# A change to a kernel

A Trainium2 kernel in raw Bass. Each change is traced through the code before it is run; then its result is given, and at the end why.

## The inputs

The reference program's inputs, by name, type and shape:

~~~text
x: float32 [4, 256, 256]
ctx_512: float32 [4, 256, 64]
L0_xattn_W0: float32 [8, 64, 32]
L0_xattn_a_self0: float32 [8, 32]
L0_xattn_a_neigh0: float32 [8, 32]
L0_xattn_b0: float32 [8, 32]
L0_xattn_W1: float32 [8, 256, 32]
L0_xattn_a_self1: float32 [8, 32]
L0_xattn_a_neigh1: float32 [8, 32]
L0_xattn_b1: float32 [8, 32]
L0_ffn_w_router: float32 [256, 8]
L0_ffn_w_gate: float32 [8, 256, 512]
L0_ffn_w_up: float32 [8, 256, 512]
L0_ffn_w_down: float32 [8, 512, 256]
L1_xattn_Wq: float32 [64, 64]
L1_xattn_Wk: float32 [64, 64]
L1_xattn_gamma_raw: float32 []
L1_ffn_ln1_w: float32 [256]
L1_ffn_ln2_w: float32 [256]
L1_ffn_Wq: float32 [256, 4096]
L1_ffn_Wk: float32 [256, 512]
L1_ffn_Wv: float32 [256, 512]
L1_ffn_Wo: float32 [4096, 256]
L1_ffn_Wr: float32 [256, 32]
L1_ffn_expert_bias: float32 [32]
L1_ffn_Wg: float32 [32, 256, 128]
L1_ffn_Wu: float32 [32, 256, 128]
L1_ffn_Wd: float32 [32, 128, 256]
L1_ffn_Wsg: float32 [256, 128]
L1_ffn_Wsu: float32 [256, 128]
L1_ffn_Wsd: float32 [128, 256]
~~~

## The kernel

This version passes the check below. Parts that the changes do not touch are left out, as marked.

~~~python
from contextlib import ExitStack
import numpy as np
import concourse.bass as bass
from concourse import mybir
P = 128
B, N, D = 4, 256, 256
T = B * N // P
NT = N // P
HC = D // P
FC = 64
GH, GO = 8, 32
E0, I0, K0 = 8, 512, 2
# ... lines 13 to 15 left out
REP = NH // KV
EPS = 1e-5
MASK = 1e10
NEG = 0.2
ROW = 32
TR = ROW + 2 * GH
QUAD = 4
RING = 6
O_RING = 6
SLOTS = B * N * K0
TILES = (SLOTS + E0 * (P - 1)) // P
# ... lines 27 to 33 stand in the diff
I32 = mybir.dt.int32
ALU = mybir.AluOpType
ACT = mybir.ActivationFunctionType
X = mybir.AxisListType.X
def split_product(pe, out, lhs, rhs, first, last):
    pe.matmul(out, lhs[0], rhs[0], start=first, stop=False)
    pe.matmul(out, lhs[0], rhs[1], start=False, stop=False)
    return pe.matmul(out, lhs[1], rhs[0], start=False, stop=last)
def bcast(ap, where, count):
    return ap.unsqueeze(where).to_broadcast(
        list(ap.shape[:where]) + [count] + list(ap.shape[where:]))
# ... lines 45 to 47 left out
    def link(self, ins):
        self.n += 1
        ins.then_inc(self.sem, 1)
        self.eng.wait_ge(self.sem, self.n)
# ... lines 52 to 65 left out
def build(nc, x, ctxT, W0, W1, a_self0, a_neigh0, a_self1, a_neigh1, b01,
          w_router, w_gate, w_up, w_down, WqT, WkT, gamma, ln1, ln2, Wq, Wk, Wv, Wo, Wr, ebias,
          Wg, Wu, Wd, ident_in, ind_in, rope_q, rope_k, causal_in, before_in, out):
    with ExitStack() as ctx:
        def sb(name, shape, dt=F32):
            return ctx.enter_context(nc.sbuf_tensor(name, shape, dt))
        def sem(name):
            return ctx.enter_context(nc.semaphore(name))
        bank = [ctx.enter_context(nc.psum_tensor(f"bank{i}", [P, 512], F32)) for i in range(8)]
        xs = sb("xs", [P, T, D])
        actT = sb("actT", [P, HC, B * N])
        norm = sb("norm", [P, T, D])
# ... lines 78 to 89 left out
        sq = sb("sq", [P, D])
# ... lines 91 to 106 left out
        wr0 = sb("wr0", [P, HC, E0])
# ... lines 108 to 112 left out
        flat = lambda a: a[:].rearrange("p a n -> p (a n)")
        adj = flat(norm).rearrange("p (a u n) -> p a u n", a=B, u=NT)
        h1T = flat(actT).rearrange("p (a c n) -> p a c n", a=B, c=HC)
        feat = (rq, rk)
        avec1 = flat(kv)[:, 0:2 * D].rearrange("p (a n) -> p a n", a=2)
        wa_tmp1 = flat(kv)[:, 2 * D:6 * D].rearrange("p (a n) -> p a n", a=4)
        hgT = flat(norm)[:, 0:2 * I0].rearrange("p (a c n) -> p a c n", a=2, c=I0 // P)
        x1T = route[:].rearrange("p a t e -> p (a t e)")[:, 0:2 * HC * N].rearrange("p (a c n) -> p a c n", a=2, c=HC)
        early = ctx.enter_context(ExitStack())
        def sb_early(name, shape, dt=F32):
            return early.enter_context(nc.sbuf_tensor(name, shape, dt))
        first_use = early.enter_context(ExitStack())
        avec = first_use.enter_context(nc.sbuf_tensor("avec", [P, 2, D], F32))
        wa_tmp = first_use.enter_context(nc.sbuf_tensor("wa_tmp", [P, 2, D], F32))
# ... lines 127 to 135 left out
        w0 = sb_early("w0", [FC, D])
        w1 = sb_early("w1", [P, HC, D])
# ... lines 138 to 152 left out
        sb_early("raise", [P, SPARE])
        w_all = sb_early("w_all", [P, E0, 3, GU])
        hot = sb_early("hot", [P, K0 * T, P], BF16)
        early.close()
        wq_g = sb("wq_g", [P, HC, REP * HD])
        wk_g = sb("wk_g", [P, HC, HD])
        wv_g = sb("wv_g", [P, HC, HD])
        sparse = ctx.enter_context(ExitStack())
        def sb_sparse(name, shape, dt=F32):
            return sparse.enter_context(nc.sbuf_tensor(name, shape, dt))
        xg = sb_sparse("xg", [P, 3, D])
        xgT = sb_sparse("xgT", [P, 2, HC, P])
        gact = sb_sparse("gact", [P, 2, I0])
# ... lines 166 to 192 stand in the diff
        parts = ctx.enter_context(ExitStack())
        def sb_parts(name, shape, dt=F32R):
            return parts.enter_context(nc.sbuf_tensor(name, shape, dt))
        gate_r = sb_parts("gate_r", [P, 2, 2, HC, I1])
        up_r = sb_parts("up_r", [P, 2, 2, HC, I1])
        down_r = sb_parts("down_r", [P, 2, 2, I1 // P, D])
        hidT = sb_parts("hidT", [P, 2, 2, I1 // P, 512])
        gate_0 = sb_parts("gate_0", [P, 2, HC, I1])
        up_0 = sb_parts("up_0", [P, 2, HC, I1])
        down_0 = sb_parts("down_0", [P, 2, I1 // P, D])
# ... lines 203 to 208 left out
        def sb_resting(name, shape):
            return resting.enter_context(nc.sbuf_tensor(name, shape, F32))
        sb_resting("below", [P, 2 * O_RING // 3, 512])
        norm_b = sb_resting("norm_b", [P, T // 2, D])
# ... lines 213 to 215 left out
        gathered.enter_context(nc.sbuf_tensor("first_wo", [P, 2, REP, D], F32))
        ytok = gathered.enter_context(nc.sbuf_tensor("ytok", [P, K0, T, D], F32))
        gathered.close()
        wo_r = sb("wo_r", [P, 2, 2, REP, D], F32R)
        rot_c = sb("rot_c", [P, 2, 512])
        rot_s = sb("rot_s", [P, 2, 512])
        qT = flat(norm).rearrange("p (a n) -> p a n", a=4)
        prob = sb("prob", [P, 4, 3 * P])
        pmin = sb("pmin", [P, 4, 2])
        psum_ = sb("psum_", [P, 4, 2])
        pinv = sb("pinv", [P, 4, 2])
        probT = sb("probT", [P, 2, 3 * P])
        norm2 = sb("norm2", [P, T // 2, D])
        ms = sb("ms", [P, T])
        rms = sb("rms", [P, T])
        wo_g = sb("wo_g", [P, REP, D])
        gate_w = sb("gate_w", [P, 2, HC, I1])
# ... lines 233 to 248 stand in the diff
            "st_ready", "col_ready", "col_copied", "feat_ready", "feat_copied", "st_copied", "adj_ready",
            "adj_bias", "z_ready", "z_copied", "z_rest", "z_pool", "z_dve", "edge_done", "alpha_done", "alphaT_ready",
            "alphaT_act", "alphaT_dve", "row_inv", "av_done", "g_norm", "g_max", "g_exps", "g_elu",
            "x1_ready", "x1_added",
            "norm_done", "normT_ready", "normT_copied",
            "aT_ready", "aT_used", "tok_var", "tok_sd", "x3_var", "x3_sd",
            "logit_ready", "rexp_done", "rmax_done", "sq_done", "ms_done", "rms_done", "norm2_done", "norm2T_ready", "x3_added",
            "gu1", "silu1", "hid1", "down1", "acc1", "whi1", "wlo1", "hidf1", "hidh1", "actT_hi", "actT_lo",
            "wqk_hi", "wqk_lo", "wo_hi", "wo_lo",
            "q_ready", "q_swapped", "q_taken", "q_sin", "q_rot",
# ... lines 259 to 262 left out
        mix = {
            1: dict(E=E1 + 1, IC=I1 // P, scale=1.0, wt=wt1, gu=S["gu1"], silu=S["silu1"],
# ... lines 265 to 288 left out
        def z_place(k):
            return bank[2][:, k % 2 * N:k % 2 * N + N]
        def copied_by_dve(k):
            return k % 2 == 1
        Q_BANK, S_BANK, PT_BANK, O_BANK, W_BANK = bank[0:2], bank[2:4], bank[4], bank[5], bank[6:8]
# ... lines 294 to 307 left out
        def turn2_bank(t):
            return (Q_BANK[0], Q_BANK[1], bank[1], bank[3])[t // 2][:, t % 2 * D:t % 2 * D + D]
        def logit_bank(half):
            return (Q_BANK[0] if half == 0 else bank[6])[:, 0:T // 2 * E1].rearrange("p (t e) -> p t e", t=T // 2)
# ... lines 312 to 317 left out
        def turn_bank(t):
            return (W_BANK[t] if t < 2 else bank[2 + t]) if t < 4 else W_BANK[t % 2]
# ... lines 320 to 333 left out
        def _(sp):
# ... lines 335 to 351 left out
            for e in range(E0):
# ... lines 353 to 358 left out
            def load_expert(which, e, par):
# ... lines 360 to 362 left out
                s = expert_in[which][par]
                sel = (lambda w: w[bass.ds(e, 1)].rearrange("e (c p) n -> p (e c) n", p=P))
                sp.dma_start(gate_w[:, par, :, 0:I], sel(g)).then_inc(s, 16)
                sp.dma_start(up_w[:, par, :, 0:I], sel(u)).then_inc(s, 16)
                sp.dma_start(down_w[:, par, 0:m["IC"], :], sel(d)).then_inc(s, 16)
            def load_experts(which):
# ... lines 369 to 372 left out
                with sp.Fori(0, pairs) as i:
                    for par in range(2):
                        e = i * 2 + (2 + par)
                        sp.wait_ge(m["wlo"], e * 3 - 3)
                        sp.sem_inc(S["sp_held"])
                        load_expert(which, e, par)
# ... lines 379 to 389 left out
            def store_graph(b):
                sp.wait_ge(S["norm_done"], NT * b + NT)
                sp.dma_start(x_rows[NT * b * P:(NT * b + NT) * P, :].rearrange("(u p) c -> p u c", p=P),
                             norm[:, NT * b:NT * b + NT, :]).then_inc(S["rows_out"], 16)
            for b in range(B - 1):
                store_graph(b)
            sp.wait_ge(S["x1_added"], B)
            sp.dma_start(before[:], before_in).then_inc(S["before_in"], 16)
            store_graph(B - 1)
            sp.dma_start(rq[:], rope_q).then_inc(S["att_in"], 16)
# ... lines 400 to 413 stand in the diff
                load_queries(g)
                sp.wait_ge(S["wo_lo"], REP // 2 * g)
                load_output(g)
                sp.wait_ge(S["q_ready"], ((2 * g - 1) * JOBS) + 1)
                load_values(g)
            load_experts(1)
            for half in range(2):
                sp.wait_ge(mix[1]["acc"], 4 * E1 + 2 * half + 2)
                sp.dma_start(out.rearrange("b (u p) c -> p (b u) c", p=P)[:, 4 * half:4 * half + 4],
                             xs[:, 4 * half:4 * half + 4, :]).then_inc(S["out_done"], 16)
            sp.wait_ge(S["out_done"], 32)
        @block.tensor
        def _(pe):
            def features_of_sim(half):
                for j in range(2):
                    pe.matmul(bank[4 + 2 * half + j][0:FC, :], wqk[:, j, :], ctx_all[:, 512 * half:512 * half + 512],
                              start=True, stop=True).then_inc(S["qk_ready"], 1)
            def similarity(t):
                pe.wait_ge(S["qk_copied"], 2 if t < 2 else 4)
                if t >= 4:
                    pe.wait_ge(S["sim_copied"], t - 3)
                pe.matmul(bank[4 + t % 4][:, 0:N], qkT[:, 0, t * P:t * P + P],
                          qkT[:, 1, t // NT * N:t // NT * N + N], start=True, stop=True
                          ).then_inc(S["sim_ready"], 1)
            def find_rows():
# ... lines 439 to 445 stand in the diff
                FEAT, MISC, PTB, OB = bank[0], bank[1], bank[3:6], bank[6:8]
                pe.wait_ge(S["wa_done"], 1)
                pe.wait_ge(S["ctx_in"], 16)
                def sources(r):
                    layer, b = divmod(r, B)
                    if layer == 0:
                        return 1, lambda c: ctx_all[:, b * N:b * N + N]
                    return HC, lambda c: h1T[:, b, c, :]
                def prep(r):
                    if r >= B:
# ... lines 456 to 473 left out
                def features(r, nt):
# ... lines 475 to 479 left out
                    for c in range(ks):
                        mm = pe.matmul(FEAT[:, nt * D:nt * D + D], src(c)[:, nt * P:nt * P + P],
# ... lines 482 to 518 left out
                def turn_x1(r):
# ... lines 520 to 523 left out
                    for nt in range(NT):
                        for c in range(HC):
                            mm = pe.transpose(FEAT[:, nt * D + c * P:nt * D + c * P + P],
                                              x1T[:, r % 2, c, nt * P:nt * P + P], ident[:])
                    mm.then_inc(S["x1_ready"], 1)
                def turn_graph(b):
# ... lines 530 to 534 left out
                    for nt in range(NT):
                        for c in range(HC):
                            mm = pe.transpose(MISC[:, nt * D + c * P:nt * D + c * P + P],
                                              norm[:, NT * b + nt, c * P:c * P + P], ident[:])
                    mm.then_inc(S["normT_ready"], NT)
                def route_graph(b):
# ... lines 541 to 544 left out
                    for t in range(NT * b, NT * b + NT):
                        for c in range(HC):
                            mm = pe.matmul(bank[2][:, t * E0:(t + 1) * E0], actT[:, c, t * P:t * P + P],
# ... lines 548 to 578 left out
            GB, UB, DB = bank[0:2], bank[2:4], bank[4:8]
# ... lines 580 to 602 left out
            def down(s, mod):
# ... lines 604 to 612 left out
                for j in range(4):
                    mm = split_product(
                        pe, DB[2 * (mod % 2) + j // 2][:, j % 2 * D:j % 2 * D + D],
# ... lines 616 to 628 left out
            def logits(half):
# ... lines 630 to 632 left out
                for j in range(4):
                    t = 4 * half + j
                    for c in range(HC):
                        mm = pe.matmul(logit_bank(half)[:, j, :], actT[:, c, t * P:t * P + P], wr1[:, c, :],
# ... lines 637 to 652 left out
            def rank_slots():
                pe.wait_ge(S["before_in"], 16)
                pe.wait_ge(S["chosen_done"], 1)
                pe.matmul(bank[3][:, 0:(T + 1) * E0].rearrange("p (t e) -> p t e", e=E0), before[:, 0:P],
                          marks[:].rearrange("p e t -> p t e"), start=True, stop=False)
                pe.wait_ge(S["earlier_done"], 1)
                pe.matmul(bank[3][:, E0:(T + 1) * E0].rearrange("p (t e) -> p t e", e=E0), ones[:],
                          earlier[:].rearrange("p e t -> p t e")[:, 0:T, :], start=False, stop=True
                          ).then_inc(S["count_ready"], 1)
            def sparse_mixture():
                GB, UB, XB, HB, YB = bank[0:2], bank[2:4], bank[4], bank[5], bank[6:8]
                flat_w = w_all[:].rearrange("p e m n -> p (e m n)")
                ats = {}
                def turn_rows(j):
# ... lines 667 to 669 left out
                    for c in range(HC):
                        mm = pe.transpose(XB[:, j % 2 * D + c * P:j % 2 * D + c * P + P], xg[:, j % 3, c * P:c * P + P], ident[:])
                    mm.then_inc(S["xg_turned"], 1)
                def gate(j):
                    ats[j] = pe.value_load(w_at[0:1, j:j + 1], min_val=0, max_val=(E0 - 1) * WROW)
# ... lines 675 to 677 left out
                    for c in range(HC):
                        mm = pe.matmul(GB[j % 2][:], xgT[:, j % 2, c, :], flat_w[:, bass.ds(ats[j] + c * I0, I0)],
                                       start=c == 0, stop=c == HC - 1)
                    mm.then_inc(S["gate_ready"], 1)
                def up(j):
                    if j >= 2:
                        pe.wait_ge(S["hid_done"], j - 1)
                    for c in range(HC):
                        mm = pe.matmul(UB[j % 2][:], xgT[:, j % 2, c, :], flat_w[:, bass.ds(ats[j] + (GU + c * I0), I0)],
# ... lines 687 to 697 left out
                def down(j):
                    pe.wait_ge(S["hgT_copied"], j + 1)
                    if j >= 2:
                        pe.wait_ge(S["y_copied"], j - 1)
                    for c in range(I0 // P):
                        mm = pe.matmul(YB[j % 2][:, 0:D], hgT[:, j % 2, c, :], flat_w[:, bass.ds(ats[j] + (2 * GU + c * D), D)],
                                       start=c == 0, stop=c == I0 // P - 1)
                    mm.then_inc(S["y_ready"], 1)
                pe.wait_ge(S["w_all_in"], 16 * 3 * E0)
                pe.wait_ge(S["owner_done"], 1)
                pe.wait_ge(S["sim_copied"], T - 3)
                turn_rows(0)
                for j in range(TILES + 1):
                    if j < TILES:
# ... lines 712 to 714 left out
                    if j < TILES:
                        up(j)
                    if j + 1 < TILES:
# ... lines 718 to 720 left out
            def symmetric():
                pe.wait_ge(S["sig_kept"], T)
                for t in range(T):
# ... lines 724 to 726 left out
                    for mt in range(NT):
                        mm = pe.transpose(bank[2 + t % 2][:, mt * P:mt * P + P],
# ... lines 729 to 737 left out
            def attention():
                def project(n, blk, i):
# ... lines 740 to 743 left out
                    if i == 0:
                        pe.wait_ge(S["wv_in"], 16 * g + 16)
                        for j in range(4):
# ... lines 747 to 751 left out
                            for c in range(HC):
                                mm = pe.matmul(dst[:, j * HD:j * HD + HD], actT[:, c, t * P:t * P + P], wv_g[:, c, :],
# ... lines 754 to 794 left out
                def project_out(u):
# ... lines 796 to 803 left out
                    for nt in range(NT):
                        mm = split_product(
                            pe, W_BANK[b2][:, nt * D:nt * D + D],
# ... lines 807 to 848 left out
        def _(act):
            chain = Chain(act, S["act_chain"])
            def graph_attention():
                FEAT, PTB = bank[0], bank[3:6]
                def copy_z(k):
# ... lines 854 to 859 left out
                    for nt in range(NT):
                        ins = act.activation(alpha[:, k % RING, nt * N:nt * N + N], z_place(k), ACT.Identity,
                                             bias=s_col[:, r % 2, nt, h:h + 1], scale=NEG if k % 2 else 1.0)
                    ins.then_inc(S["z_copied"], 1)
                def copy_features(r):
                    act.wait_ge(S["feat_ready"], NT * (r + 1))
                    act.activation(feat[r % 2].rearrange("p u c -> p (u c)"), FEAT[:], ACT.Copy
                                   ).then_inc(S["feat_copied"], 1)
                def exps(k):
# ... lines 869 to 872 left out
                    for nt in range(NT):
                        ins = act.activation(alpha[:, k % RING, nt * N:nt * N + N], alpha[:, k % RING, nt * N:nt * N + N],
                                             ACT.Exp, bias=edge_min[:, k % RING, nt:nt + 1], scale=-1.0,
                                             accum_out=row_sum[:, j % 2, nt, k % QUAD:k % QUAD + 1])
                    ins.then_inc(S["alpha_done"], 1)
                def copy_T(k):
# ... lines 879 to 882 left out
                    act.activation(alphaT[:, j % 2, k % QUAD].rearrange("p m n -> p (m n)"), PTB[k % 3][:],
                                   ACT.Copy).then_inc(S["alphaT_act"], 1)
# ... lines 885 to 891 left out
                def copy_graph(b):
                    act.wait_ge(S["normT_ready"], NT * b + NT)
                    cols = actT[:, :, NT * b * P:(NT * b + NT) * P]
                    act.activation(cols.rearrange("p c (u n) -> p u c n", u=NT),
                                   bank[1].rearrange("p (u c n) -> p u c n", u=NT, c=HC), ACT.Copy
                                   ).then_inc(S["normT_copied"], NT)
                act.wait_ge(S["ind_in"], 16)
                act.activation(ind[:], ind_f[:], ACT.Copy).then_inc(S["ind_done"], 1)
# ... lines 900 to 916 left out
            def high_parts(e, par):
                m = mix[1]
                act.wait_ge(expert_in[1][par], e * 24 + (48 - 24 * par))
# ... lines 920 to 924 left out
                for w, r in ((gate_w[:, par], gate_0[:, 0] if first else gate_r[:, par, 0]),
                             (up_w[:, par], up_0[:, 0] if first else up_r[:, par, 0]),
                             (down_w[:, par], down_0[:, 0] if first else down_r[:, par, 0])):
                    act.activation(r, w, ACT.Copy).then_inc(m["whi"], 1)
            def gates(s, mod):
# ... lines 930 to 933 left out
                act.activation(silu[:, mod % 2, :], bank[mod % 2][:], ACT.Silu, scale=m["scale"]).then_inc(m["silu"], 1)
# ... lines 935 to 943 left out
            def squares(t):
# ... lines 945 to 947 left out
                act.activation(sq[:], xs[:, t, :], ACT.Square, scale=1.0 / 16, accum_out=ms[:, t:t + 1]
                               ).then_inc(S["sq_done"], 1)
            def scaled_rows(t):
# ... lines 951 to 953 left out
                act.activation(norm2[:, t % 4, :], xs[:, t, :], ACT.Copy, scale=rms[:, t:t + 1]).then_inc(S["norm2_done"], 1)
            def copy_rows2(t):
                act.wait_ge(S["norm2T_ready"], t // 2 * 2 + 2)
                for c in range(HC):
                    ins = act.activation(actT[:, c, t * P:t * P + P], turn2_bank(t)[:, c * P:c * P + P],
                                         ACT.Copy, scale=lnw[:, 1, c:c + 1])
                ins.then_inc(S["normT_copied"], 1)
            def exps_of_logits(half):
                act.wait_ge(S["logit_ready"], 2 + half)
                act.activation(route[:, 0, 4 * half:4 * half + 4, :], logit_bank(half), ACT.Exp, scale=-1.0
                               ).then_inc(S["rexp_done"], 1)
            def sparse_mixture():
                GB, XB, HB, YB = bank[0:2], bank[4], bank[5], bank[6:8]
                def copy_rows(j):
# ... lines 968 to 970 left out
                    act.activation(xgT[:, j % 2].rearrange("p c n -> p (c n)"), XB[:, j % 2 * D:j % 2 * D + D], ACT.Copy
                                   ).then_inc(S["xgT_copied"], 1)
                def gates(j):
# ... lines 974 to 976 left out
                    act.activation(gact[:, j % 2, :], GB[j % 2][:], ACT.Silu, scale=0.5).then_inc(S["gact_done"], 1)
                def copy_hidden(j):
# ... lines 979 to 981 left out
                    act.activation(hgT[:, j % 2].rearrange("p c n -> p (c n)"), HB[:], ACT.Copy).then_inc(S["hgT_copied"], 1)
                def copy_out(j):
                    act.wait_ge(S["y_ready"], j + 1)
                    if j >= 3:
                        act.wait_ge(S[f"y_out{j % 3}"], 16 * (j // 3))
                    act.activation(yg[:, j % 3, :], YB[j % 2][:, 0:D], ACT.Copy).then_inc(S["y_copied"], 1)
                copy_rows(0)
                for j in range(TILES + 1):
                    if j < TILES:
# ... lines 991 to 993 left out
                    if j + 1 < TILES:
# ... lines 995 to 997 left out
            def scaled_copy(which, t, src):
                act.wait_ge(S["normT_ready"], which * T + t + 1)
                for c in range(HC):
                    ins = act.activation(actT[:, c, t * P:t * P + P], src[:, c * P:c * P + P],
                                         ACT.Copy, scale=lnw[:, which - 1, c:c + 1])
# ... lines 1003 to 1007 left out
            def roots_out(b):
# ... lines 1009 to 1011 left out
                act.activation(sd3[:, 1, sl], mv3[:, sl, 1], ACT.Sqrt, bias=eps[:, 1:2], scale=1.0 + EPS
                               ).then_inc(S["x3_sd"], 1)
            def high_weights(g, p):
# ... lines 1015 to 1019 left out
                act.activation(wqk_r[:, g % 2, 0, :, WQK_PARTS[p]], src, ACT.Copy).then_inc(S["wqk_hi"], 1)
            def attention():
                act.wait_ge(S["att_in"], 48)
                def swap_halves(n, blk, i):
# ... lines 1024 to 1029 left out
                    act.activation(swap[0:64, m % 2, :], Q_BANK[n % 2][64:P, :], ACT.Copy)
                    act.activation(swap[64:P, m % 2, :], Q_BANK[n % 2][0:64, :], ACT.Copy).then_inc(S["q_swapped"], 1)
                def high_outputs(g, p):
# ... lines 1033 to 1035 left out
                    act.activation(wo_r[:, g % 2, 0, 2 * p:2 * p + 2], wo_g[:, 2 * p:2 * p + 2], ACT.Copy
                                   ).then_inc(S["wo_hi"], 1)
                def exps(u):
                    act.wait_ge(S["s_shift"], u + 1)
                    for nt in range(NT):
                        ins = act.activation(prob[:, u % 4, nt * P:nt * P + (nt + 1) * P],
                                             prob[:, u % 4, nt * P:nt * P + (nt + 1) * P], ACT.Exp,
                                             bias=pmin[:, u % 4, nt:nt + 1], scale=-1.0,
                                             accum_out=psum_[:, u % 4, nt:nt + 1])
                    ins.then_inc(S["p_exp"], 1)
                def copy_T(u):
# ... lines 1047 to 1049 left out
                    act.activation(probT[:, u % 2, :], PT_BANK[:, 0:3 * P], ACT.Copy).then_inc(S["pT_copied"], 1)
                def high_out(u):
# ... lines 1052 to 1054 left out
                    act.activation(o_ring[:, u % O_RING, 0, :], O_BANK[:, 0:N], ACT.Copy).then_inc(S["o_high"], 1)
# ... lines 1056 to 1091 left out
            def copy_sim_features(half):
                for j in range(2):
                    act.wait_ge(S["qk_ready"], 2 * half + j + 1)
                    act.activation(qkT[:, j, 512 * half:512 * half + 512], bank[4 + 2 * half + j][0:FC, :], ACT.Copy
                                   ).then_inc(S["qk_copied"], 1)
            def similarity():
                act.activation(gam[:, 1:2], gam[:, 0:1], ACT.Sigmoid).then_inc(S["gam_done"], 1)
                for t in range(T):
                    act.wait_ge(S["sim_ready"], t + 1)
                    act.activation(sim[:, t, :], bank[4 + t % 4][:, 0:N], ACT.Copy).then_inc(S["sim_copied"], 1)
                    act.wait_ge(S["sim_copied"], t + 1)
                    act.activation(sig[:, t, :], sim[:, t, :], ACT.Sigmoid, scale=1.0 / 16).then_inc(S["sig_done"], 1)
            x_tiles = x.rearrange("b (u p) c -> p (b u) c", p=P)
            act.dma_start(ctx_all[:], ctxT.rearrange("c b n -> c (b n)")).then_inc(S["ctx_in"], 16)
            act.dma_start(xs[:, 0:NT, :], x_tiles[:, 0:NT, :]).then_inc(S["x_lead"], 16)
            act.dma_start(ident[:], ident_in).then_inc(S["ident_in"], 16)
            act.dma_start(xs[:, NT:, :], x_tiles[:, NT:, :]).then_inc(S["x_in"], 16)
            graph_attention()
            act.wait_ge(S["zero_done"], 1)
            act.wait_ge(S["rmax_done"], 1)
            act.activation(route[:, 0, :, 0:E0], route[:, 0, :, 0:E0], ACT.Exp).then_inc(S["rexp_done"], 1)
            act.wait_ge(S["sim_in"], 48)
            copy_sim_features(0)
# ... lines 1115 to 1120 stand in the diff
            sparse_mixture()
            roots_in(0)
            roots_out(0)
            roots_in(1)
            for t in range(NT):
                scaled_copy(1, t, turn_bank(t))
            roots_out(1)
            for t in range(NT, 2 * NT):
                scaled_copy(1, t, turn_bank(t))
            attention()
            mixture()
        @block.gpsimd
        def _(pool):
# ... lines 1134 to 1174 left out
            def low_parts(e, par=None):
                m = mix[1]
                first = isinstance(e, int) and e in (0, 3)
                par = e % 2 if isinstance(e, int) else par
                for j, (w, r) in enumerate(((gate_w[:, par], gate_0[:] if first else gate_r[:, par]),
                                            (up_w[:, par], up_0[:] if first else up_r[:, par]),
                                            (down_w[:, par], down_0[:] if first else down_r[:, par]))):
                    pool.wait_ge(m["whi"], e * 3 + (j + 1))
                    pool.tensor_tensor(r[:, 1], w, r[:, 0].bitcast(F32), ALU.subtract).then_inc(m["wlo"], 1)
            def later_low_parts():
# ... lines 1185 to 1187 left out
                with pool.Fori(0, pairs) as i:
                    for par in range(2):
                        low_parts(i * 2 + (4 + par), par)
# ... lines 1191 to 1208 left out
            def sines(n, blk, i):
# ... lines 1210 to 1216 left out
                pool.tensor_tensor(rot_s[:, m % 2].rearrange("p (b n) -> p b n", b=2),
                                   swap[:, m % 2].rearrange("p (b n) -> p b n", b=2),
                                   bcast(tab[:, 1, :], 1, 2), ALU.mult).then_inc(S["q_sin"], 1)
            def gather_rows(j):
                if j >= 3:
                    pool.wait_ge(S["xg_turned"], j - 2)
                pool.indirect_dma_start(
                    out=xg[:, j % 3, :], out_offset=None, in_=x_rows,
                    in_offset=bass.IndirectOffsetOnAxis(ap=row_id[:, j:j + 1], axis=0)).then_inc(S[f"xg_in{j % 3}"], 16)
            pool.wait_ge(S["rows_out"], 16 * B)
            pool.wait_ge(S["idx_done"], 1)
            for j in range(3):
                gather_rows(j)
            for p in range(2):
                low_weights(0, p)
            pool.wait_ge(S["sig_done"], T)
# ... lines 1233 to 1249 stand in the diff
                    sines(*q)
                if (part := wqk_part_in(k)) is not None:
                    low_weights(*part)
                if (part := wo_part_in(k)) is not None:
                    low_outputs(*part)
                if k in (AU - 10, AU - 9, AU + 5, AU + 6):
                    inverse_rms((AU - 10, AU - 9, AU + 5, AU + 6).index(k))
                if k in (AU - 7, AU - 4, AU - 2):
                    low_parts((AU - 7, AU - 4, AU - 2).index(k))
            for t in range(4, T):
# ... lines 1260 to 1263 left out
        def _(dve):
# ... lines 1265 to 1286 left out
            def graph_attention():
                FEAT, MISC, PTB, OB = bank[0], bank[1], bank[3:6], bank[6:8]
# ... lines 1289 to 1327 left out
                def edges(k):
# ... lines 1329 to 1332 left out
                    for nt in range(NT):
                        ins = dve.tensor_tensor_reduce(
                            out=alpha[:, k % RING, nt * N:nt * N + N], in0=alpha[:, k % RING, nt * N:nt * N + N],
                            in1=adj[:, r % B, nt, :], scale=1.0, scalar=3.0e38, op0=ALU.add, op1=ALU.min,
# ... lines 1337 to 1362 left out
                def add_x1(r):
                    b = r - B
                    rows = xs[:, NT * b:NT * b + NT, :].rearrange("p u c -> p (u c)")
                    dve.wait_ge(S["x1_ready"], b + 1)
                    dve.tensor_tensor(rows, FEAT[:], rows, ALU.add).then_inc(S["x1_added"], 1)
# ... lines 1368 to 1417 left out
            def router0():
                R = lambda j: route[:, j, :, 0:E0]
                logits = bank[2][:, 0:T * E0].rearrange("p (t e) -> p t e", t=T)
                dve.wait_ge(S["logit_ready"], 1)
                chain.link(dve.tensor_reduce(rcol[:, 0, :], logits, X, ALU.max))
                dve.tensor_tensor(R(0), logits, bcast(rcol[:, 0, :], 2, E0), ALU.subtract).then_inc(S["rmax_done"], 1)
# ... lines 1424 to 1426 left out
                chain.link(dve.tensor_tensor(padded[:, :, 0:E0], R(0), bcast(rcol[:, 2, :], 2, E0), ALU.mult))
# ... lines 1428 to 1430 left out
                chain.link(dve.memset(rtop[:, :, K0:8], -1.0))
# ... lines 1432 to 1434 left out
                dve.tensor_tensor(chosen, kept[:, :, 0:E0], padded[:, :, 0:E0], ALU.not_equal).then_inc(S["chosen_done"], 1)
                dve.wait_ge(S["chosen_done"], 1)
                flat2 = lambda a: a[:].rearrange("p e t -> p (e t)")
                dve.tensor_tensor_scan(flat2(earlier), flat2(same_e), flat2(marks), 0.0, ALU.mult, ALU.add
                                       ).then_inc(S["earlier_done"], 1)
                weight, place, rank = (spread[:, j] for j in range(3))
                count, tiles, end, start = (tally[:, j, :] for j in range(4))
                dve.scalar_tensor_tensor(weight, chosen, 0.25, padded[:, :, 0:E0], ALU.mult, ALU.mult)
                dve.wait_ge(S["count_ready"], 1)
                chain.link(dve.tensor_scalar(count, bank[3][:, T * E0:(T + 1) * E0], P / 2 - 0.5, 1.0 / P, ALU.add, ALU.mult))
                chain.link(dve.tensor_scalar(count, count, ROUND, None, ALU.add))
                chain.link(dve.tensor_scalar(tiles, count, ROUND, None, ALU.subtract))
                chain.link(dve.tensor_tensor_scan(end, ones[:, 0:E0], tiles, 0.0, ALU.mult, ALU.add))
                chain.link(dve.tensor_tensor(start, end, tiles, ALU.subtract))
                chain.link(dve.scalar_tensor_tensor(
                    place, bcast(start, 1, T), float(P), bank[3][:, 0:T * E0].rearrange("p (t e) -> p t e", t=T),
                    ALU.mult, ALU.add))
                chain.link(dve.scalar_tensor_tensor(rank, place, 1.0, chosen, ALU.add, ALU.mult))
                dve.tensor_reduce(last[:, 0, :], rank, X, ALU.max)
                chain.link(dve.tensor_reduce(last[:, 1, :], rank, X, ALU.add))
# ... lines 1455 to 1470 stand in the diff
                                      bcast(at_row[:, k * T:k * T + T], 2, P), ALU.is_equal).then_inc(S["place_done"], 1)
                chain.link(dve.tensor_tensor(ends, bcast(before[:, P:P + TILES], 2, E0), bcast(end, 1, TILES), ALU.is_ge))
# ... lines 1473 to 1481 stand in the diff
                    chain.link(dve.tensor_reduce(w_tok[:, k, :], pick[:], X, ALU.add))
            def router1(half, part):
                ts = slice(4 * half, 4 * half + 4)
                R = lambda j: route[:, j, ts, :]
                if part == 0:
                    dve.wait_ge(S["rexp_done"], 2 + half)
                    chain.link(dve.tensor_scalar(R(0), R(0), 1.0, None, ALU.add))
                    chain.link(dve.reciprocal(R(0), R(0)))
                    chain.link(dve.tensor_tensor(R(1), R(0), bcast(eb[:], 1, T // 2), ALU.add))
                    for t in range(4 * half, 4 * half + 4):
# ... lines 1492 to 1502 left out
                chain.link(dve.tensor_tensor(wt1[:, 0:E1, ts].rearrange("p e t -> p t e"), R(4),
                                             bcast(rcol[:, 1, ts], 2, E1), ALU.mult))
# ... lines 1505 to 1519 left out
            def sparse_mixture():
                UB = bank[2:4]
                steps = TOPK // 8 + 1
                each = -(-T * steps // TILES)
                for j in range(TILES):
# ... lines 1525 to 1531 left out
            def split_activations(n, cols, count):
                dve.wait_ge(S["normT_copied"], n * T + cols.stop // P)
                dve.tensor_copy(actT_r[:, 0, :, cols], actT[:, :, cols]).then_inc(S["actT_hi"], 1)
                dve.wait_ge(S["actT_hi"], count)
                dve.tensor_tensor(actT_r[:, 1, :, cols], actT[:, :, cols], actT_r[:, 0, :, cols].bitcast(F32),
                                  ALU.subtract).then_inc(S["actT_lo"], 1)
            DB = bank[4:8]
            def multiply(s, mod):
# ... lines 1540 to 1544 left out
                dve.tensor_tensor(hidf[:, qp, :], silu[:, qp, :], bank[2 + qp][:], ALU.mult).then_inc(m["hidf"], 1)
# ... lines 1546 to 1550 left out
            def add(s, mod):
# ... lines 1552 to 1554 left out
                for j in range(4):
# ... lines 1556 to 1563 left out
                    else:
                        w = wt[:, bass.ds((s - (mod % 2)) // 2, 1), t:t + 1].rearrange("p e t -> p (e t)")
                    ins = dve.scalar_tensor_tensor(xs[:, t, :], DB[2 * (mod % 2) + j // 2][:, j % 2 * D:j % 2 * D + D],
# ... lines 1567 to 1569 left out
            def copy_rows2(t):
                dve.wait_ge(S["norm2T_ready"], t // 2 * 2 + 2)
                for c in range(HC):
                    ins = dve.tensor_scalar(actT[:, c, t * P:t * P + P], turn2_bank(t)[:, c * P:c * P + P],
# ... lines 1574 to 1591 left out
                router1(1, 1)
                multiply(5, 1)
                dve.wait_ge(S["x3_added"], 4)
                add(3, 3)
                add(4, 0)
                expert_steps(dve, steps, lambda s, mod: None if isinstance(s, int) and s in (AHEAD, AHEAD + 1) else body(s, mod))
            def learned():
                for t in range(T):
                    dve.wait_ge(S["aT_ready"], t + 1)
                    dve.tensor_tensor(x3[:, t, :], bank[2 + t % 2][:, 0:N], sig[:, t, :], ALU.add).then_inc(S["aT_used"], 1)
                dve.wait_ge(S["aT_used"], T)
# ... lines 1603 to 1609 stand in the diff
                    dve.wait_ge(S["tok_added"], K0 * t + k + 1)
            def moments(dst, src, ts):
                for t in ts:
                    ins = dve.bn_stats(stats[:, t, :], src[:, t, :])
                chain.link(ins)
                for t in ts:
                    ins = dve.bn_aggr(dst[:, t, :], stats[:, t, :])
                return ins
            def measure(b):
                moments(mv, xs, tiles_of(b)[1]).then_inc(S["tok_var"], 1)
            def mix_learned(b):
# ... lines 1621 to 1657 left out
            def attention():
                dve.wait_ge(S["att_in"], 48)
                def cosines(n, blk, i):
# ... lines 1661 to 1673 left out
                    dve.tensor_tensor(rot_c[:, m % 2].rearrange("p (b n) -> p b n", b=2),
                                      Q_BANK[n % 2].rearrange("p (b n) -> p b n", b=2),
                                      bcast(tab[:, 0, :], 1, 2), ALU.mult).then_inc(S["q_taken"], 1)
# ... lines 1677 to 1692 left out
                def shift(u):
# ... lines 1694 to 1696 left out
                    for nt in range(NT):
                        ins = dve.tensor_tensor_reduce(
                            out=prob[:, u % 4, nt * P:nt * P + (nt + 1) * P],
                            in0=S_BANK[u % 2][:, nt * P:nt * P + (nt + 1) * P],
                            in1=causal[:, P - nt * P:2 * P], scale=1.0, scalar=3.0e38, op0=ALU.add, op1=ALU.min,
# ... lines 1702 to 1716 left out
                def add_out(u):
# ... lines 1718 to 1721 left out
                    rows = xs[:, t:t + NT, :]
                    dve.wait_ge(S["o_used"], u + 1)
                    dve.tensor_tensor(rows, W_BANK[b2].rearrange("p (t c) -> p t c", t=NT), rows, ALU.add
# ... lines 1725 to 1777 left out
def kernel(**inputs):
    import concourse.bacc as bacc
    from concourse.bass_utils import run_bass_kernel_spmd
    a = {k: np.asarray(v) for k, v in inputs.items()}
    flat = lambda name: a[name].reshape(-1)
    heads_last = lambda w: np.transpose(w, (1, 0, 2)).reshape(w.shape[1], -1)
    pos = np.arange(N, dtype=np.float32)
    inv = (1.0 / 10000.0 ** (np.arange(0, HD, 2, dtype=np.float32) / HD)).astype(np.float32)
    ang = (pos[:, None] * inv[None, :]).astype(np.float32).T
    cos, sin = np.cos(ang), np.sin(ang)
    rope_k = np.stack([np.concatenate([cos, cos]), np.concatenate([-sin, sin])], 1).astype(np.float32)
# ... lines 1789 to 1799 stand in the diff
        ind[[GH + h, ROW + GH + h], h, 1] = -1.0
    arrays = dict(
        x=a["x"], ctxT=np.transpose(a["ctx_512"], (2, 0, 1)),
        W0=heads_last(a["L0_xattn_W0"]), W1=heads_last(a["L0_xattn_W1"]),
        a_self0=flat("L0_xattn_a_self0"), a_neigh0=flat("L0_xattn_a_neigh0"),
        a_self1=flat("L0_xattn_a_self1"), a_neigh1=flat("L0_xattn_a_neigh1"),
        b01=np.stack([flat(n).reshape(HC, P).T for n in ("L0_xattn_b0", "L0_xattn_b1")], 1),
        w_router=a["L0_ffn_w_router"], w_gate=a["L0_ffn_w_gate"], w_up=a["L0_ffn_w_up"],
        w_down=a["L0_ffn_w_down"], WqT=a["L1_xattn_Wq"].T, WkT=a["L1_xattn_Wk"].T,
        gamma=flat("L1_xattn_gamma_raw"), ln1=a["L1_ffn_ln1_w"].reshape(HC, P).T,
        ln2=a["L1_ffn_ln2_w"].reshape(HC, P).T, Wq=a["L1_ffn_Wq"], Wk=a["L1_ffn_Wk"],
        Wv=a["L1_ffn_Wv"], Wo=a["L1_ffn_Wo"], Wr=a["L1_ffn_Wr"], ebias=a["L1_ffn_expert_bias"],
        Wg=np.concatenate([a["L1_ffn_Wg"], a["L1_ffn_Wsg"][None]]),
        Wu=np.concatenate([a["L1_ffn_Wu"], a["L1_ffn_Wsu"][None]]),
        Wd=np.concatenate([a["L1_ffn_Wd"], a["L1_ffn_Wsd"][None]]),
        ident_in=np.eye(P, dtype=np.float32), ind_in=ind, rope_q=rope_q, rope_k=rope_k, causal_in=causal,
        before_in=before)
    nc = bacc.Bacc("TRN2", target_bir_lowering=False, num_devices=1)
    feeds, args = {}, {}
    for name, v in arrays.items():
        v = np.ascontiguousarray(v)
        feeds[f"in_{name}"] = v
        args[name] = nc.dram_tensor(f"in_{name}", v.shape, mybir.dt.from_np(v.dtype), kind="ExternalInput").ap()
    args["out"] = nc.dram_tensor("out_0", (B, N, D), F32, kind="ExternalOutput").ap()
# ... lines 1824 to 1826 left out
~~~

## The check

Each version is built for the chip and then run in the instruction-level simulator with its race detector on. The run must end, and the outputs must be finite and agree with the reference within bounds. A version can fail by a data race, a semaphore race, a deadlock, NaN or inf, wrong values, a read of memory that it has not written, or a refusal by the build. The simulator fills memory that was never written with NaN and refuses most reads of bytes that still belong to an earlier tile.

## Change 1, to the kernel above

~~~diff
--- before.py
+++ after.py
@@ -27,7 +27,7 @@
 GU = HC * I0
 WROW = 3 * GU
 ROUND = float(2 ** 23)
-SPARE = 122
+SPARE = 186
 F32 = mybir.dt.float32
 F32R = mybir.dt.float32r
 BF16 = mybir.dt.bfloat16
@@ -166,27 +166,29 @@
         hid = sb_sparse("hid", [P, 2, I0])
         yg = sb_sparse("yg", [P, 3, D])
         sb_sparse("ahead", [P, 2 * HC * (REP + 1) * HD])
-        before = sb_sparse("before", [P, P + TILES + P + 1])
+        before = sb_sparse("before", [P, P + TILES + P + 1 + TILES])
         ones = sb_sparse("ones", [P, P])
         marks = sb_sparse("marks", [P, E0, T + 1])
         earlier = sb_sparse("earlier", [P, E0, T + 1])
         same_e = sb_sparse("same_e", [P, E0, T + 1])
         chosen = marks[:].rearrange("p e t -> p t e")[:, 0:T, :]
-        spread = sb_sparse("spread", [P, 3, T, E0])
+        spread = flat(actT)[:, (K0 * T + E0) * TILES:(K0 * T + E0) * TILES + 3 * T * E0].rearrange(
+            "p (j t e) -> p j t e", j=3, t=T)
         pick = sb_sparse("pick", [P, T, E0])
         tally = sb_sparse("tally", [P, 4, E0])
         ends = flat(actT)[:, K0 * T * TILES:(K0 * T + E0) * TILES].rearrange("p (j e) -> p j e", e=E0)
         tile_hot = flat(actT)[:, 0:K0 * T * TILES].rearrange("p (n j) -> p n j", j=TILES)
-        token = sb_sparse("token", [P, K0 * T, 2 * TILES], BF16)
+        token = sb_sparse("token", [P, K0 * T, 3 * TILES], BF16)
         at_f = sb_sparse("at_f", [P, K0, T])
         at_tile = sb_sparse("at_tile", [P, K0 * T])
         at_row = sb_sparse("at_row", [P, K0 * T])
-        low_id = sb_sparse("low_id", [P, TILES])
+        ids = sb_sparse("ids", [P, 3, TILES])
         row_id = sb_sparse("row_id", [P, TILES], I32)
+        unused = sb_sparse("unused", [P, TILES])
+        put_id = sb_sparse("put_id", [P, TILES], I32)
         owner = sb_sparse("owner", [P, TILES])
         w_at = sb_sparse("w_at", [P, TILES], I32)
         last = sb_sparse("last", [P, 2, T])
-        slot = sb_sparse("slot", [P, K0, T], I32)
         w_tok = sb_sparse("w_tok", [P, K0, T])
         sparse.close()
         actT_r = sb("actT_r", [P, 2, HC, B * N], F32R)
@@ -233,16 +235,16 @@
         up_w = sb("up_w", [P, 2, HC, I1])
         down_w = sb("down_w", [P, 2, I1 // P, D])
         x_rows = nc.dram_tensor("x_rows", (T * P, D), F32, kind="Internal").ap()
-        y_rows = nc.dram_tensor("y_rows", (TILES * P, D), F32, kind="Internal").ap()
+        y_rows = nc.dram_tensor("y_rows", (SLOTS + 3 * P, D), F32, kind="Internal").ap()
         S = {n: sem(n) for n in (
             "x_in", "ident_in", "const_in", "gat_in", "gat1_in", "sim_in", "w_all_in", "before_in",
             "xg_in0", "xg_in1", "xg_in2", "y_out0", "y_out1", "y_out2",
-            *(f"tok_in{t}" for t in range(T)),
+            *(f"tok_in{b}" for b in range(B)),
             "att_in", "wqk_in", "wv_in", "wo_in", "moe_in0", "moe_in1",
             "dve_held", "pe_held", "pool_held", "sp_held",
             "dve_chain", "pool_chain", "act_chain",
             "ctx_in", "ind_in", "x_lead", "x_var", "x_base", "x_rms", "ind_done", "zero_done", "wa_done", "row_zeroed",
-            "chosen_done", "earlier_done", "count_ready", "slot_done", "owner_done", "place_done", "idx_ready", "idx_done", "rows_out",
+            "chosen_done", "earlier_done", "count_ready", "owner_done", "hot_done", "kind_done", "put_done", "place_done", "idx_ready", "idx_done", "rows_out",
             "xg_turned", "xgT_copied", "gate_ready", "up_ready", "gact_done", "hid_done",
             "hid_turned", "hgT_copied", "y_ready", "y_copied", "tok_added", "sig_kept", "sig_scaled", "gam_half",
             "qk_ready", "qk_copied", "sim_ready", "sim_copied", "sig_done", "gam_done",
@@ -400,14 +402,15 @@
             sp.dma_start(rk[:], rope_k).then_inc(S["att_in"], 16)
             load_queries(0)
             load_values(0)
-            def store_rows(j):
-                sp.wait_ge(S["y_copied"], j + 1)
-                sp.dma_start(y_rows[j * P:j * P + P, :], yg[:, j % 3, :]).then_inc(S[f"y_out{j % 3}"], 16)
-            for j in range(TILES):
-                store_rows(j)
+            for par in range(3):
+                sp.wait_ge(S[f"y_out{par}"], 16 * len(range(par, TILES, 3)))
+            for b in range(B):
+                for k in range(K0):
+                    rows = y_rows[(k * T + NT * b) * P:(k * T + NT * b + NT) * P, :]
+                    sp.dma_start(ytok[:, k, NT * b:NT * b + NT, :], rows.rearrange("(u p) c -> p u c", p=P)
+                                 ).then_inc(S[f"tok_in{b}"], 16)
             def load_output(g):
                 sp.dma_start(wo_g[:], Wo.rearrange("(g r p) n -> g p r n", g=KV, p=P)[g]).then_inc(S["wo_in"], 16)
-            sp.wait_ge(S["tok_in7"], 16 * K0)
             load_output(0)
             for g in range(1, KV):
                 sp.wait_ge(S["wqk_lo"], len(WQK_PARTS) * g)
@@ -439,7 +442,8 @@
                 for n in range(K0 * T):
                     if n % T == 0:
                         pe.wait_ge(S["place_done"], n // T + 1)
-                    mm = pe.matmul(bank[2][:, 0:2 * TILES], hot[:, n, :], token[:, n, :],
+                        pe.wait_ge(S["kind_done"], n // T + 1)
+                    mm = pe.matmul(bank[2][:, 0:3 * TILES], hot[:, n, :], token[:, n, :],
                                    start=n == 0, stop=n == K0 * T - 1)
                 mm.then_inc(S["idx_ready"], 1)
             def graph_attention():
@@ -1115,6 +1119,10 @@
             for p in range(3):
                 high_weights(0, p)
             copy_sim_features(1)
+            act.wait_ge(S["hot_done"], 1)
+            for k in range(K0):
+                act.activation(token[:, k * T:k * T + T, 2 * TILES:], tile_hot[:, k * T:k * T + T, :], ACT.Copy,
+                               scale=float(k + 1)).then_inc(S["kind_done"], 1)
             for p in range(3, len(WQK_PARTS)):
                 high_weights(0, p)
             similarity()
@@ -1233,17 +1241,20 @@
             pool.wait_ge(S["gam_half"], 1)
             pool.tensor_scalar(sig.rearrange("p t n -> p (t n)"), sig.rearrange("p t n -> p (t n)"), gam[:, 2:3], None, ALU.mult
                                ).then_inc(S["sig_scaled"], 1)
+            def put_rows(j):
+                pool.wait_ge(S["y_copied"], j + 1)
+                pool.indirect_dma_start(
+                    out=y_rows, out_offset=bass.IndirectOffsetOnAxis(ap=put_id[:, j:j + 1], axis=0),
+                    in_=yg[:, j % 3, :], in_offset=None).then_inc(S[f"y_out{j % 3}"], 16)
+            pool.wait_ge(S["put_done"], 1)
             for j in range(3, TILES):
                 gather_rows(j)
                 if j - 1 < len(WQK_PARTS):
                     low_weights(0, j - 1)
-            for par in range(3):
-                pool.wait_ge(S[f"y_out{par}"], 16 * len(range(par, TILES, 3)))
-            for t in range(T):
-                for k in range(K0):
-                    pool.indirect_dma_start(
-                        out=ytok[:, k, t, :], out_offset=None, in_=y_rows,
-                        in_offset=bass.IndirectOffsetOnAxis(ap=slot[:, k, t:t + 1], axis=0)).then_inc(S[f"tok_in{t}"], 16)
+                if j >= 5:
+                    put_rows(j - 5)
+            for j in range(TILES - 5, TILES):
+                put_rows(j)
             pool.wait_ge(S["att_in"], 48)
             for k in range(FIRST, END):
                 if (q := job_in(k, 1)) is not None:
@@ -1455,16 +1466,16 @@
                 flat3 = lambda a: a.rearrange("p k t -> p (k t)")
                 dve.tensor_scalar(at_f[:, 0, :], last[:, 0, :], -1.0, None, ALU.add)
                 chain.link(dve.scalar_tensor_tensor(at_f[:, 1, :], last[:, 1, :], -1.0, last[:, 0, :], ALU.add, ALU.subtract))
-                dve.tensor_copy(slot[:], at_f[:]).then_inc(S["slot_done"], 1)
                 chain.link(dve.tensor_scalar(at_tile[:], flat3(at_f[:]), 0.5 - P / 2, 1.0 / P, ALU.add, ALU.mult))
                 chain.link(dve.tensor_scalar(at_tile[:], at_tile[:], 1.5 * ROUND, None, ALU.add))
                 chain.link(dve.tensor_scalar(at_tile[:], at_tile[:], 1.5 * ROUND, None, ALU.subtract))
                 dve.scalar_tensor_tensor(at_row[:], at_tile[:], -float(P), flat3(at_f[:]), ALU.mult, ALU.add)
-                chain.link(dve.tensor_tensor(tile_hot, bcast(before[:, P:P + TILES], 1, K0 * T), bcast(at_tile[:], 2, TILES),
-                                             ALU.is_equal))
-                dve.tensor_scalar(token[:, :, 0:TILES], tile_hot, before[:, P + TILES + P:], None, ALU.mult)
+                dve.tensor_tensor(tile_hot, bcast(before[:, P:P + TILES], 1, K0 * T), bcast(at_tile[:], 2, TILES),
+                                  ALU.is_equal).then_inc(S["hot_done"], 1)
+                dve.wait_ge(S["hot_done"], 1)
+                dve.tensor_scalar(token[:, :, 0:TILES], tile_hot, before[:, P + TILES + P:P + TILES + P + 1], None, ALU.mult)
                 for k in range(K0):
-                    dve.tensor_tensor(token[:, k * T:k * T + T, TILES:], tile_hot[:, k * T:k * T + T, :],
+                    dve.tensor_tensor(token[:, k * T:k * T + T, TILES:2 * TILES], tile_hot[:, k * T:k * T + T, :],
                                       bcast(before[:, P:P + T], 2, TILES), ALU.mult)
                 for k in range(K0):
                     dve.tensor_tensor(hot[:, k * T:k * T + T, :], bcast(before[:, P + TILES:P + TILES + P], 1, T),
@@ -1473,9 +1484,14 @@
                 chain.link(dve.tensor_reduce(owner[:], ends, X, ALU.add))
                 dve.tensor_scalar(w_at[:], owner[:], float(E0 - 1), float(WROW), ALU.min, ALU.mult).then_inc(S["owner_done"], 1)
                 dve.wait_ge(S["idx_ready"], 1)
-                chain.link(dve.tensor_copy(low_id[:], bank[2][:, 0:TILES]))
-                dve.scalar_tensor_tensor(row_id[:], bank[2][:, TILES:2 * TILES], float(P), low_id[:], ALU.mult, ALU.add
-                                         ).then_inc(S["idx_done"], 1)
+                chain.link(dve.tensor_copy(ids[:], bank[2][:, 0:3 * TILES].rearrange("p (m j) -> p m j", m=3)))
+                low, high, kind = (ids[:, m, :] for m in range(3))
+                dve.scalar_tensor_tensor(row_id[:], high, float(P), low, ALU.mult, ALU.add).then_inc(S["idx_done"], 1)
+                dve.scalar_tensor_tensor(unused[:], kind, 0.0, before[:, P + TILES + P + 1:], ALU.is_equal, ALU.mult)
+                chain.link(dve.scalar_tensor_tensor(low, high, float(P), low, ALU.mult, ALU.add))
+                chain.link(dve.scalar_tensor_tensor(low, kind, float(T * P), low, ALU.mult, ALU.add))
+                dve.scalar_tensor_tensor(put_id[:], low, -float(T * P), unused[:], ALU.add, ALU.add
+                                         ).then_inc(S["put_done"], 1)
                 for k, test in enumerate((ALU.is_equal, ALU.not_equal)):
                     chain.link(dve.tensor_tensor(pick[:], rank, bcast(last[:, 0, :], 2, E0), test))
                     chain.link(dve.tensor_tensor(pick[:], pick[:], weight, ALU.mult))
@@ -1603,7 +1619,7 @@
             def tiles_of(b):
                 return slice(NT * b, NT * b + NT), range(NT * b, NT * b + NT)
             def gather(t):
-                dve.wait_ge(S[f"tok_in{t}"], 16 * K0)
+                dve.wait_ge(S[f"tok_in{t // NT}"], 16 * K0)
                 for k in range(K0):
                     dve.scalar_tensor_tensor(xs[:, t, :], ytok[:, k, t, :], w_tok[:, k, t:t + 1], xs[:, t, :],
                                              ALU.mult, ALU.add).then_inc(S["tok_added"], 1)
@@ -1789,11 +1805,12 @@
     rope_q = (rope_k * np.float32(-1.0 / np.sqrt(HD))).astype(np.float32)
     causal = np.zeros((P, 2 * P), np.float32)
     causal[:, P:] = np.triu(np.full((P, P), 1e9, np.float32), 1)
-    before = np.zeros((P, P + TILES + P + 1), np.float32)
+    before = np.zeros((P, P + TILES + P + 1 + TILES), np.float32)
     before[:, :P] = np.triu(np.ones((P, P), np.float32), 1)
     before[:, P:P + TILES] = np.arange(TILES, dtype=np.float32)
     before[:, P + TILES:P + TILES + P] = np.arange(P, dtype=np.float32)
     before[:, P + TILES + P] = np.arange(P, dtype=np.float32)
+    before[:, P + TILES + P + 1:] = SLOTS + B * N + np.arange(P)[:, None] + P * (np.arange(TILES)[None] % 3)
     ind = np.zeros((TR, GH, 2), np.float32)
     for h in range(GH):
         ind[[h, ROW + h], h, 0] = -1.0
~~~

### Trace

1. The diff, hunk by hunk.
 - `SPARE` goes 122 to 186, so early pad `raise` grows and `w_all` and `hot` move up 256 bytes.
 - `before` gains TILES columns. `spread` moves into `actT`. `token` becomes 3*TILES wide. `low_id` becomes `ids`. `unused` and `put_id` are new, and `slot` goes.
 - `y_rows` becomes SLOTS+3P rows. `tok_in` is per graph. `hot_done`, `kind_done` and `put_done` are new, and `slot_done` goes.
 - SP drops `store_rows`, waits on all `y_out`, and loads `ytok` plainly. The `tok_in7` wait goes.
 - PE `find_rows` waits on `kind_done` and writes 69 columns of `bank[2]`.
 - ACT writes the third part of `token`.
 - Pool scatters with `put_rows`, and its gathers into `ytok` go.
 - DVE computes `hot_done`, `ids`, `row_id`, `unused` and `put_id`. `gather` waits on `tok_in{t // NT}`.
 - The host fills the new columns of `before`.

2. Constants. T=8, NT=2, SLOTS=2048, TILES=(2048+1016)//128=23. `y_rows` has 2048+384=2432 rows. `before` is 128+23+128+1+23=303 wide on both sides of the DMA. `P+TILES+P` is the single partition-number column, and the scalar slice is now bounded to it; `before[:, P + TILES + P + 1:]` is 23 wide, as `unused` needs.

3. Are the scatter indices right? A filled slot gets low=p, high=t, kind=k+1. Then `put_id` = 128t+p+1024(k+1)-1024, giving 0..1023 for k=0 and 1024..2047 for k=1. An empty slot has kind 0, low 0 and high 0, so `unused` = 3072+p+128(j%3) and `put_id` = 2048+p+128(j%3), at most 2431. That is in bounds. Within one DMA every index is distinct: tokens are unique, and empty rows differ by p. Every row 0..2047 is written, since each token has two choices, so `ytok` reads nothing unwritten. The bf16 values 0..127, 0..7 and 1..2 are exact, and each output element has at most one nonzero product.

4. Does k match the weights? `at_f[:, 0]` comes from the max rank, and `w_tok` for k=0 uses `is_equal` to `last[:, 0, :]`. SP reads rows `(k * T + NT * b) * P` into `ytok[:, k, ...]`. This agrees.

5. Can two scatters collide in the spare rows? Tiles j and j+3 share them. `copy_out(j+3)` waits for `y_out{j % 3}` >= 16*((j+3)//3), for example j=3 waits 16, which is scatter 0 complete. Only then does `y_copied` reach 4, and `put_rows(3)` waits for that. Tiles j, j+1 and j+2 use different thirds. This also gives one semaphore increment in flight per `y_out` name, so no wait is met by a mixture. For tile 22, 22%3=1 and 22//3=7: the wait is 112, seven earlier scatters 1,4,...,19.

6. Does Pool's loop stop? j=3: `gather_rows(3)` waits `xg_turned` 1. j=5 adds `put_rows(0)`, waiting `y_copied` 1. That needs tile 0's `down`, whose rows were gathered long before. j=12: gather waits 10 turns, then `put_rows(7)` waits `y_copied` 8; `copy_out(7)` needs scatter 4, issued at j=9. `down(7)` needs `y_copied` 6. The tail issues 18..22; `copy_out(22)` needs scatter 19, which precedes it in the tail. The lag of five tiles never makes a tile wait on its own scatter.

7. SP's waits. The counts are `len(range(par, 23, 3))` = 8, 8, 7, matching j=0..21, 1..22 and 2..20. After them all writes into `y_rows` have landed, since the Trainium skill's DMA page says the full increment is what shows data landed. Each `tok_in{b}` gets two DMAs, 32, and DVE waits `16 * K0` = 32. Both must finish, so sharing is harmless.

8. The removed `tok_in7` wait stood before `load_output(0)`. Could `wo_g` overlie something still read? All `y_out` waits now stand above it on SP, hence every `down`, `w_all` read and `yg` read is over. `ytok` itself follows `first_wo`. With `wo_r` twice `first_wo`, REP=8 puts `ytok` at 16384..32768 of that region, all of it under `wo_r`, which ends at 32768. `wo_g` lies after `norm2`, outside both. Writers of `wo_r[:, 1]` likely follow every `gather`, by waits in the left-out lines.

9. `spread` in `actT`: floats 24*23=552 to 744. `tile_hot` has 0..368 and `ends` 368..552, so there is no overlap, and 744 < 2048. Old readers are the router matmuls, behind `logit_ready`. The next writer of those columns is `scaled_copy(1, t)` for t=4,5 on ACT, which follows `gather`, which is after linked `w_tok` on DVE. Closed.

10. `hot_done` replaces a chain link. The unlinked `at_row` before it finishes before the waited instruction's successor needs it. `token` parts 0:23 and 23:46 are DVE's, 46:69 ACT's: disjoint bytes. PE waits `place_done` and `kind_done` to 1 for n<8 and 2 from n=8, so all three parts are covered.

11. `bank[2]` columns 64..68 are new to `find_rows`. The first matmul has start, covering all 69. DVE reads after `idx_ready`. `up(0)` overwrites the bank only after gathered rows, behind `idx_done`, which follows the linked copy to `ids`.

12. DVE tail: `row_id` reads `low` before the later in-place write in program order, with no wait between the two; `unused` is covered by the waits of the linked instructions that precede `put_id`. Pool waits `put_done` before the first scatter. Operands are SBUF fp32 with int32 output, and the index is [P,1], the same form as `row_id`.

13. Could ACT's wait on `hot_done` close a cycle? DVE needs `count_ready` from PE `rank_slots`. If PE ran `similarity(4)` first, it would wait on `sim_copied`, which ACT gives only later. PE's top-level order is left out, so this is open. ACT has already served `qk_copied` 4, so similarity tiles 0..3 cannot block.

14. Placement. Sparse tiles lie under `w_all`. Growth in bytes: `before` +92, `spread` -768, `token` +736, `ids` +184, `unused` +92, `put_id` +92, `slot` -64: +364, against +256 of `raise`. Does `w_tok` now run into `w_all`? That needs 108 bytes of old slack, before any rounding of the tensors' starts. The early tiles in lines 127 to 152 are left out, so the total cannot be formed. An overlap would be a race or corrupted first-expert weights.

15. Weighing. The printed lines order most of the new accesses. The riskiest new access is the scatter to shared spare rows, closed by `act.wait_ge(S[f"y_out{j % 3}"], 16 * (j // 3))`. Remaining risks are the unseen slack below `w_all` and the unseen PE order. The forecast is a pass.

Verdict before the run: it passes the check (chance of passing: 69 in 100).

### Result

The version passed the check. It also gave the right result on a Trainium2 chip.

## Why change 1 passed

A near version failed with a data race:

~~~text
RaceCondition: Single-core race (core 0)
WRITE(y_rows) without proper synchronization with prior op WRITE(y_rows) that updates y_out2 to 32, but this WRITE only waited on y_out2 >= 16. Both are SDMA packets (numbered per (queue, engine) ring, over the whole run, in the order their producers registered them): prior is packet #16 on SWDGE queue 0 (qPoolDynamic) engine 14; current is packet #20 on SWDGE queue 0 (qPoolDynamic) engine 14: same ring (engine 14), but no packet from #16 up to (not including) #20 carries DMB or WB, and a bit on the later packet itself orders nothing before it. Remedy: DMB or WB on the earlier packet (or one b [cut]
[cut]
~~~

From that version to this one (the hunks that bear on the fault; one other is left out):

~~~diff
--- before.py
+++ after.py
@@ -167,5 +167,5 @@
         yg = sb_sparse("yg", [P, 3, D])
         sb_sparse("ahead", [P, 2 * HC * (REP + 1) * HD])
-        before = sb_sparse("before", [P, P + TILES + P + 2])
+        before = sb_sparse("before", [P, P + TILES + P + 1 + TILES])
         ones = sb_sparse("ones", [P, P])
         marks = sb_sparse("marks", [P, E0, T + 1])
@@ -236,5 +236,5 @@
         down_w = sb("down_w", [P, 2, I1 // P, D])
         x_rows = nc.dram_tensor("x_rows", (T * P, D), F32, kind="Internal").ap()
-        y_rows = nc.dram_tensor("y_rows", (SLOTS + P, D), F32, kind="Internal").ap()
+        y_rows = nc.dram_tensor("y_rows", (SLOTS + 3 * P, D), F32, kind="Internal").ap()
         S = {n: sem(n) for n in (
             "x_in", "ident_in", "const_in", "gat_in", "gat1_in", "sim_in", "w_all_in", "before_in",
@@ -1488,5 +1488,5 @@
                 low, high, kind = (ids[:, m, :] for m in range(3))
                 dve.scalar_tensor_tensor(row_id[:], high, float(P), low, ALU.mult, ALU.add).then_inc(S["idx_done"], 1)
-                dve.tensor_scalar(unused[:], kind, 0.0, before[:, P + TILES + P + 1:], ALU.is_equal, ALU.mult)
+                dve.scalar_tensor_tensor(unused[:], kind, 0.0, before[:, P + TILES + P + 1:], ALU.is_equal, ALU.mult)
                 chain.link(dve.scalar_tensor_tensor(low, high, float(P), low, ALU.mult, ALU.add))
                 chain.link(dve.scalar_tensor_tensor(low, kind, float(T * P), low, ALU.mult, ALU.add))
@@ -1806,10 +1806,10 @@
     causal = np.zeros((P, 2 * P), np.float32)
     causal[:, P:] = np.triu(np.full((P, P), 1e9, np.float32), 1)
-    before = np.zeros((P, P + TILES + P + 2), np.float32)
+    before = np.zeros((P, P + TILES + P + 1 + TILES), np.float32)
     before[:, :P] = np.triu(np.ones((P, P), np.float32), 1)
     before[:, P:P + TILES] = np.arange(TILES, dtype=np.float32)
     before[:, P + TILES:P + TILES + P] = np.arange(P, dtype=np.float32)
     before[:, P + TILES + P] = np.arange(P, dtype=np.float32)
-    before[:, P + TILES + P + 1] = SLOTS + B * N + np.arange(P, dtype=np.float32)
+    before[:, P + TILES + P + 1:] = SLOTS + B * N + np.arange(P)[:, None] + P * (np.arange(TILES)[None] % 3)
     ind = np.zeros((TR, GH, 2), np.float32)
     for h in range(GH):
~~~

Each expert's slots are padded to whole tiles, and `put_rows` scatters the padding too. The easiest place to break is where those padding rows land. Here `put_id` for an empty slot becomes 2048 + p + 128·(j % 3), from `SLOTS + B * N + np.arange(P)[:, None] + P * (np.arange(TILES)[None] % 3)` less `float(T * P)`. Only tiles j and j+3 can meet. They are ordered: `act.wait_ge(S[f"y_out{j % 3}"], 16 * (j // 3))` holds `copy_out(j+3)` until scatter j has landed, and `put_rows(j+3)` waits for that copy's `y_copied`.

The near version gave every tile the same 128 rows, 2048 + p. Neighbouring scatters have no wait between them for the earlier one's completion. Its message names a prior write that brings `y_out2` to 32, so scatter 5, and a later one that waited only for 16. The later one is likely scatter 6 or 7; the message does not say which tile.

The rule comes from the message: two writes on the same ring are not ordered by the ring without DMB or WB. The Trainium skill's DMA page agrees that only the full completion count shows that data has landed. The near version's colliding rows lie above 2047 and `ytok` never loads them, so its race need not change the output. Its chip behaviour is not run.

The trace in hindsight. The forecast was right. Step 5 decided it: spare rows shared only by tiles j and j+3, closed by the `y_out` wait before `copy_out`; step 3 gave the correct index range. Step 11 is false in "`bank[2]` columns 64..68 are new to `find_rows`": the old matmul covered `2 * TILES` = 46 columns and the new one 69, so 46..68 are new, 23 columns. Its conclusion stands, since the first matmul starts all 69.

Steps 13 and 14 left doubts resting on left-out lines: PE's order around `similarity`, and slack below `w_all`. The byte sum +364 against +256 recounts correctly. The pass shows that neither caused a failure. Steps 8 and 9 also leaned on unprinted waits for the writers of `wo_r[:, 1]` and for the order of `scaled_copy` after `gather`.

To carry over. When padded tiles are scattered by index to DRAM, check where the padding rows land as well as the real ones: each set of dump rows may be reused only by a scatter that is ordered after the previous user's completion, here by a wait chain that includes its full completion count.
